# Causal masking of layer 1's diagonal score tiles: moved from a TensorE mask matmul into the VectorE row-max, with the mask table stored in the retired gate buffers

A Trainium2 kernel in raw Bass, reviewed for correctness before it was run.

## The reference

~~~python
import numpy as np
import jax
import jax.numpy as jnp
def _softmax(x, axis=-1):
    return jax.nn.softmax(x, axis=axis)
def _gelu(x):
    return jax.nn.gelu(x, approximate=True)
def _silu(x):
    return jax.nn.silu(x)
def _sigmoid(x):
    return jax.nn.sigmoid(x)
def _layernorm(x, axis=-1, eps=1e-05):
    m = jnp.mean(x, axis=axis, keepdims=True)
    v = jnp.var(x, axis=axis, keepdims=True)
    return (x - m) / jnp.sqrt(v + eps)
def _scatter_add(tgt, idx, src, axis=0):
    return tgt.at[idx].add(src)
def _segment_sum(src, seg, n):
    return jax.ops.segment_sum(src, seg, n)
kernel_name = 'mk_adaln_d2_jaxref_r8_c4432d'
def setup_inputs(seed: int=0):
    np.random.seed(seed)
    _w = jnp.asarray
    def _L0_attn_setup():
        import jax, jax.numpy as jnp
        import numpy as np
        INDIM = 128
        NHEADS = 16
        DK = INDIM // NHEADS
        DV = INDIM // NHEADS
        B, S = (4, 256)
        key = jax.random.key(seed)
        ks = jax.random.split(key, 5)
        x = jax.random.normal(ks[0], (B, S, INDIM), dtype=jnp.float32)
        std_qk = np.sqrt(2.0 / (INDIM + DK)).astype(np.float32)
        std_v = np.sqrt(2.0 / (INDIM + DV)).astype(np.float32)
        Wq = jax.random.normal(ks[1], (NHEADS * DK, INDIM), dtype=jnp.float32) * std_qk
        Wk = jax.random.normal(ks[2], (NHEADS * DK, INDIM), dtype=jnp.float32) * std_qk
        Wv = jax.random.normal(ks[3], (NHEADS * DV, INDIM), dtype=jnp.float32) * std_v
        std_o = np.sqrt(2.0 / (NHEADS * DV + INDIM)).astype(np.float32)
        Wo = jax.random.normal(ks[4], (INDIM, NHEADS * DV), dtype=jnp.float32) * std_o
        bq = jnp.zeros((NHEADS * DK,), jnp.float32)
        bk = jnp.zeros((NHEADS * DK,), jnp.float32)
        bv = jnp.zeros((NHEADS * DV,), jnp.float32)
        bo = jnp.zeros((INDIM,), jnp.float32)
        return {'x': x, 'Wq': Wq, 'bq': bq, 'Wk': Wk, 'bk': bk, 'Wv': Wv, 'bv': bv, 'Wo': Wo, 'bo': bo}
    _L0_attn_in = _L0_attn_setup()
    def _L0_ffn_setup():
        import jax, jax.numpy as jnp
        import numpy as np
        B, S, H = (2, 256, 128)
        N, F, SF, K = (16, 128, 512, 1)
        key = jax.random.key(seed)
        ks = jax.random.split(key, 7)
        std = 0.02
        return {'hidden_states': jax.random.normal(ks[0], (B, S, H), dtype=jnp.float32), 'router_w': jax.random.normal(ks[1], (N, H), dtype=jnp.float32) * std, 'gate_up_proj': jax.random.normal(ks[2], (N, H, 2 * F), dtype=jnp.float32) * std, 'down_proj': jax.random.normal(ks[3], (N, F, H), dtype=jnp.float32) * std, 'shared_gate_w': jax.random.normal(ks[4], (SF, H), dtype=jnp.float32) * std, 'shared_up_w': jax.random.normal(ks[5], (SF, H), dtype=jnp.float32) * std, 'shared_down_w': jax.random.normal(ks[6], (H, SF), dtype=jnp.float32) * std}
    _L0_ffn_in = _L0_ffn_setup()
    _L0_c = _w((lambda *s: np.random.randn(*s).astype(np.float32) * 0.05)(1, 128))
    _L0_wmod = _w((lambda *s: np.random.randn(*s).astype(np.float32) * 0.05)(128, 6 * 128) * 128 ** (-0.5))
    def _L1_attn_setup():
        import jax, jax.numpy as jnp
        import numpy as np
        B, T, C = (4, 256, 128)
        NQ, D = (8, C // 8)
        key = jax.random.key(seed)
        ks = jax.random.split(key, 6)
        s = 0.02
        return {'x': jax.random.normal(ks[0], (B, T, C), dtype=jnp.float32), 'Wk': jax.random.normal(ks[1], (C, D), dtype=jnp.float32) * s, 'Wv': jax.random.normal(ks[2], (C, D), dtype=jnp.float32) * s, 'Wq': jax.random.normal(ks[3], (NQ, C, D), dtype=jnp.float32) * s, 'Wp': jax.random.normal(ks[4], (NQ * D, C), dtype=jnp.float32) * s, 'bp': jnp.zeros((C,), dtype=jnp.float32)}
    _L1_attn_in = _L1_attn_setup()
    def _L1_ffn_setup():
        import jax, jax.numpy as jnp
        import numpy as np
        DIM = 128
        def _reference_tuple_inner(x, W_r, W_k, W_v, mu_r, mu_k):
            B, T, C = x.shape
            x_prev = jnp.concatenate([jnp.zeros((B, 1, C), x.dtype), x[:, :-1, :]], axis=1)
            xr = mu_r * x + (1.0 - mu_r) * x_prev
            xk = mu_k * x + (1.0 - mu_k) * x_prev
            r = jax.nn.sigmoid(jnp.einsum('btc,dc->btd', xr, W_r))
            k = jnp.einsum('btc,dc->btd', xk, W_k)
            k_act = jnp.square(jax.nn.relu(k))
            out = r * jnp.einsum('btc,dc->btd', k_act, W_v)
            new_state = x[:, -1, :]
            return (out, new_state)
        key = jax.random.key(seed)
        ks = jax.random.split(key, 6)
        B, T, C = (8, 256, DIM)
        x = jax.random.normal(ks[0], (B, T, C), dtype=jnp.float32)
        s = 1.0 / np.sqrt(C)
        W_r = jax.random.uniform(ks[1], (C, C), jnp.float32, -s, s)
        W_k = jax.random.uniform(ks[2], (C, C), jnp.float32, -s, s)
        W_v = jax.random.uniform(ks[3], (C, C), jnp.float32, -s, s)
        mu_r = jax.random.uniform(ks[4], (C,), jnp.float32)
        mu_k = jax.random.uniform(ks[5], (C,), jnp.float32)
        return {'x': x, 'W_r': W_r, 'W_k': W_k, 'W_v': W_v, 'mu_r': mu_r, 'mu_k': mu_k}
    _L1_ffn_in = _L1_ffn_setup()
    _L1_c = _w((lambda *s: np.random.randn(*s).astype(np.float32) * 0.05)(1, 128))
    _L1_wmod = _w((lambda *s: np.random.randn(*s).astype(np.float32) * 0.05)(128, 6 * 128) * 128 ** (-0.5))
    _d = {'L0_attn_x': _L0_attn_in['x'], 'L0_attn_Wq': _L0_attn_in['Wq'], 'L0_attn_bq': _L0_attn_in['bq'], 'L0_attn_Wk': _L0_attn_in['Wk'], 'L0_attn_bk': _L0_attn_in['bk'], 'L0_attn_Wv': _L0_attn_in['Wv'], 'L0_attn_bv': _L0_attn_in['bv'], 'L0_attn_Wo': _L0_attn_in['Wo'], 'L0_attn_bo': _L0_attn_in['bo'], 'L0_ffn_router_w': _L0_ffn_in['router_w'], 'L0_ffn_gate_up_proj': _L0_ffn_in['gate_up_proj'], 'L0_ffn_down_proj': _L0_ffn_in['down_proj'], 'L0_ffn_shared_gate_w': _L0_ffn_in['shared_gate_w'], 'L0_ffn_shared_up_w': _L0_ffn_in['shared_up_w'], 'L0_ffn_shared_down_w': _L0_ffn_in['shared_down_w'], 'L0_c': _L0_c, 'L0_wmod': _L0_wmod, 'L1_attn_Wk': _L1_attn_in['Wk'], 'L1_attn_Wv': _L1_attn_in['Wv'], 'L1_attn_Wq': _L1_attn_in['Wq'], 'L1_attn_Wp': _L1_attn_in['Wp'], 'L1_attn_bp': _L1_attn_in['bp'], 'L1_ffn_W_r': _L1_ffn_in['W_r'], 'L1_ffn_W_k': _L1_ffn_in['W_k'], 'L1_ffn_W_v': _L1_ffn_in['W_v'], 'L1_ffn_mu_r': _L1_ffn_in['mu_r'], 'L1_ffn_mu_k': _L1_ffn_in['mu_k'], 'L1_c': _L1_c, 'L1_wmod': _L1_wmod}
    _x0 = _d['L0_attn_x']
    _d['L0_attn_x'] = jax.random.normal(jax.random.fold_in(jax.random.key(seed), 1), (1, 2048, 128), dtype=_x0.dtype)
    del _x0
    return _d
def reference(L0_attn_x, L0_attn_Wq, L0_attn_bq, L0_attn_Wk, L0_attn_bk, L0_attn_Wv, L0_attn_bv, L0_attn_Wo, L0_attn_bo, L0_ffn_router_w, L0_ffn_gate_up_proj, L0_ffn_down_proj, L0_ffn_shared_gate_w, L0_ffn_shared_up_w, L0_ffn_shared_down_w, L0_c, L0_wmod, L1_attn_Wk, L1_attn_Wv, L1_attn_Wq, L1_attn_Wp, L1_attn_bp, L1_ffn_W_r, L1_ffn_W_k, L1_ffn_W_v, L1_ffn_mu_r, L1_ffn_mu_k, L1_c, L1_wmod):
    def _L0_attn_ref(x, Wq, bq, Wk, bk, Wv, bv, Wo, bo):
        import jax, jax.numpy as jnp
        import numpy as np
        INDIM = 128
        NHEADS = 16
        DK = INDIM // NHEADS
        DV = INDIM // NHEADS
        B, S = (4, 256)
        b, s, _ = x.shape
        q = (x @ Wq.T + bq).reshape(b, s, NHEADS, DK)
        k = (x @ Wk.T + bk).reshape(b, s, NHEADS, DK)
        v = (x @ Wv.T + bv).reshape(b, s, NHEADS, DV)
        w = jnp.einsum('bshd,bzhd->bhsz', q, k)
        w = w / jnp.sqrt(jnp.float32(DV))
        w = jax.nn.softmax(w, axis=-1)
        vw = jnp.einsum('bhsz,bzhd->bshd', w, v)
        vw = vw.reshape(b, s, NHEADS * DV)
        out = vw @ Wo.T + bo
        return out
    def _L0_ffn_ref(hidden_states, router_w, gate_up_proj, down_proj, shared_gate_w, shared_up_w, shared_down_w):
        import jax, jax.numpy as jnp
        import numpy as np
        B, S, H = (2, 256, 128)
        N, F, SF, K = (16, 128, 512, 1)
        b, s, h = hidden_states.shape
        hidden = hidden_states.reshape(-1, h)
        t = hidden.shape[0]
        logits = hidden @ router_w.T
        top_vals, top_idx = jax.lax.top_k(logits, K)
        scores = jnp.full_like(logits, -jnp.inf)
        scores = scores.at[jnp.arange(t)[:, None], top_idx].set(top_vals)
        scores = jax.nn.sigmoid(scores.astype(jnp.float32)).astype(hidden.dtype)
        routed_in = hidden[None, :, :] * scores.T[:, :, None]
        gate_up = jnp.einsum('nth,nhf->ntf', routed_in, gate_up_proj)
        gate, up = jnp.split(gate_up, 2, axis=-1)
        routed_out = jnp.einsum('ntf,nfh->nth', up * jax.nn.silu(gate), down_proj)
        expert_sum = routed_out.sum(axis=0)
        shared = jax.nn.silu(hidden @ shared_gate_w.T) * (hidden @ shared_up_w.T) @ shared_down_w.T
        return (shared + expert_sum).reshape(b, s, h)
    def _L1_attn_ref(x, Wk, Wv, Wq, Wp, bp):
        import jax, jax.numpy as jnp
        import numpy as np
        B, T, C = (4, 256, 128)
        NQ, D = (8, C // 8)
        b, t, c = x.shape
        scale = c ** (-0.5)
        k = x @ Wk
        v = x @ Wv
        q = jnp.einsum('btc,qcd->bqtd', x, Wq)
        wei = jnp.einsum('bqtd,bsd->bqts', q, k) * scale
        causal = jnp.tril(jnp.ones((t, t), dtype=bool))
        wei = jnp.where(causal, wei, -jnp.inf)
        wei = jax.nn.softmax(wei, axis=-1)
        out = jnp.einsum('bqts,bsd->btqd', wei, v)
        out = out.reshape(b, t, -1)
        return out @ Wp + bp
    def _L1_ffn_ref(x, W_r, W_k, W_v, mu_r, mu_k):
        import jax, jax.numpy as jnp
        import numpy as np
        DIM = 128
        def _reference_tuple_inner(x, W_r, W_k, W_v, mu_r, mu_k):
            B, T, C = x.shape
            x_prev = jnp.concatenate([jnp.zeros((B, 1, C), x.dtype), x[:, :-1, :]], axis=1)
            xr = mu_r * x + (1.0 - mu_r) * x_prev
            xk = mu_k * x + (1.0 - mu_k) * x_prev
            r = jax.nn.sigmoid(jnp.einsum('btc,dc->btd', xr, W_r))
            k = jnp.einsum('btc,dc->btd', xk, W_k)
            k_act = jnp.square(jax.nn.relu(k))
            out = r * jnp.einsum('btc,dc->btd', k_act, W_v)
            new_state = x[:, -1, :]
            return (out, new_state)
        return _reference_tuple_inner(x, W_r, W_k, W_v, mu_r, mu_k)[0]
    x = L0_attn_x
    mod = (_silu(L0_c) @ L0_wmod).reshape(L0_c.shape[0], 6, 1, -1)
    sa, ca, ga, sb, cb, gb = (mod[:, 0], mod[:, 1], mod[:, 2], mod[:, 3], mod[:, 4], mod[:, 5])
    ga = (2 * (ga >= 0) - 1) * jnp.maximum(jnp.abs(ga), 0.25)
    gb = (2 * (gb >= 0) - 1) * jnp.maximum(jnp.abs(gb), 0.25)
    h = _layernorm(x, axis=-1) * (1 + ca) + sa
    x = x + ga * _L0_attn_ref(h, L0_attn_Wq, L0_attn_bq, L0_attn_Wk, L0_attn_bk, L0_attn_Wv, L0_attn_bv, L0_attn_Wo, L0_attn_bo)
    h = _layernorm(x, axis=-1) * (1 + cb) + sb
    x = x + gb * _L0_ffn_ref(h, L0_ffn_router_w, L0_ffn_gate_up_proj, L0_ffn_down_proj, L0_ffn_shared_gate_w, L0_ffn_shared_up_w, L0_ffn_shared_down_w)
    mod = (_silu(L1_c) @ L1_wmod).reshape(L1_c.shape[0], 6, 1, -1)
    sa, ca, ga, sb, cb, gb = (mod[:, 0], mod[:, 1], mod[:, 2], mod[:, 3], mod[:, 4], mod[:, 5])
    ga = (2 * (ga >= 0) - 1) * jnp.maximum(jnp.abs(ga), 0.25)
    gb = (2 * (gb >= 0) - 1) * jnp.maximum(jnp.abs(gb), 0.25)
    h = _layernorm(x, axis=-1) * (1 + ca) + sa
    x = x + ga * _L1_attn_ref(h, L1_attn_Wk, L1_attn_Wv, L1_attn_Wq, L1_attn_Wp, L1_attn_bp)
    h = _layernorm(x, axis=-1) * (1 + cb) + sb
    x = x + gb * _L1_ffn_ref(h, L1_ffn_W_r, L1_ffn_W_k, L1_ffn_W_v, L1_ffn_mu_r, L1_ffn_mu_k)
    return x
_drawn_inputs = setup_inputs
def setup_inputs(seed=0):
    import zlib
    import numpy as np
    out = dict(_drawn_inputs(seed))
    spreads = {'L0_attn_bq': (0.0, 0.8),
     'L0_attn_bk': (0.0, 2.0),
     'L0_attn_bv': (0.0, 0.344),
     'L0_attn_bo': (0.0, 0.325),
     'L1_attn_bp': (0.0, 1.227)}
    factors = {'L0_ffn_router_w': 8.0,
     'L0_ffn_gate_up_proj': 8.0,
     'L0_ffn_down_proj': 8.0,
     'L0_ffn_shared_gate_w': 8.0,
     'L0_ffn_shared_up_w': 8.0,
     'L0_ffn_shared_down_w': 8.0,
     'L1_attn_Wk': 8.0,
     'L1_attn_Wv': 8.0,
     'L1_attn_Wq': 8.0,
     'L1_attn_Wp': 8.0,
     'L1_ffn_W_r': 8.0,
     'L1_ffn_W_k': 2.967,
     'L1_ffn_W_v': 2.759,
     'L1_ffn_mu_r': 8.0,
     'L1_ffn_mu_k': 4.663}
    for name, (base, spread) in spreads.items():
        noise = np.random.default_rng([zlib.crc32(name.encode()), seed]).standard_normal(out[name].shape)
        drawn = base * np.exp(spread * noise) if base else spread * noise
        out[name] = jnp.asarray(drawn.astype(out[name].dtype))
    for name, factor in factors.items():
        out[name] = (out[name] * factor).astype(out[name].dtype)
    return out
~~~

## The kernel before

This version passed the check below.

Parts that the change does not touch are left out, as marked.

~~~python
import concourse.bass as bass
from concourse import mybir
from contextlib import ExitStack
F32 = mybir.dt.float32
BF16 = mybir.dt.bfloat16
F16 = mybir.dt.float16
U32 = mybir.dt.uint32
I32 = mybir.dt.int32
ALU = mybir.AluOpType
ACT = mybir.ActivationFunctionType
AX = mybir.AxisListType
S = 2048
CH = 512
EPS = 1e-5
NEG = -1e30
LEAD = {(L, u): 5 if L == 0 or u == 7 else 4 if u > 4 else 3 for L, n in ((0, 16), (1, 8)) for u in range(n)}
MOST = (3, 5)
LAG = 1
STORED = (16 * 7, 16 * 5)
LOADED = {"k": 64, "q": 64, "k1": 32, "q1": 32}
LEVEL = 4096.0
PARTS = {("k", c): 2 for c in range(4)} | {("q", 0): 2}
PICKED = (("k", 0), ("q", 0))
PART_OF = {"k": (0, 1, 0), "q": (0, 0, 1)}
GROUPS = ((0, 12, 0, 28), (12, 16, 28, 20))
NT = 48
SLOTS = (16, 8)
UNITS = ([(c, q) for c in range(4) for q in range(4)], [(c, q) for c in range(4) for q in range(2)])
DCOLS = (8, 16)
QUADS = (4, 2)
STEPS0 = 256
PO = {n: i + 1 for i, n in enumerate(("ones", "ex", "mh", "id0", "id", "h0", "va", "cst0", "cst", "idb", "mq0", "mq",
                                      "it0", "it1", "ub0", "xp0", "ub"))}
SCALED = {n: i + 1 for i, n in enumerate(("wo", "bo", "bp", "wp", "wvv", "dn"))}
def kts(L, u):
    return 16 if L == 0 else 4 * (UNITS[1][u][0] + 1)
def first_col(L, u, kt):
    return 0 if L == 0 else max(0, 128 * (kt - 4 * UNITS[1][u][0]))
def score_tiles(L, u):
    if L == 0:
        pairs = [(qt, kb) for kb in range(4) for qt in range(4)] if u == 0 else [(qt, kb) for qt in range(4) for kb in range(4)]
        return [(qt, pair, kb) for qt, kb in pairs for pair in (1, 0)]
    return [(qt, pair, kb) for qt in range(4) for kb in range(UNITS[1][u][0] + 1) for pair in range(2)]
class Plan:
    def __init__(self):
        self.order, self.turn, self.used, self.over, self.full, self.fills = [], {}, {}, {}, {}, {}
        self.slot, self.split_eng, self.xh_prev, self.pv = {}, {}, {}, {}
        self.wide, self.masks = set(), {}
        self.xb = self.pvs = self.s_next = self.t_next = self.tails = 0
        self.xh_key = [None, None]
        self.n_eng = {"dv": 0, "po": 0}
        self.gate, self.piece = {}, {}
    def stage(self, *a):
        self.order.append(a)
# ... lines 55 to 74 left out
    def project(self, kind, c, bank, half=None):
        self.slot[kind, c] = len(self.slot)
        self.take((kind, c), bank)
        self.stage("project", kind, c, half)
# ... lines 79 to 82 left out
def make_plan():
    P = Plan()
# ... lines 85 to 100 left out
    def at(step, *fns, book=later):
        for fn in fns:
            book.setdefault(step, []).append(fn)
    def at_side(step, *fns):
        at(step, *fns, book=light)
    def beside(key, *a):
# ... lines 107 to 132 left out
    def route(s, c, wait=3):
# ... lines 134 to 136 left out
        at(s + wait + 1, lambda: beside("logits", c))
        at_side(s + wait + 1.5, lambda: P.stage("top", c))
        at_side(s + wait + 2, lambda: P.stage("prep", c))
    def sort(s, g):
        t0, t1 = GROUPS[g][:2]
# ... lines 142 to 175 left out
    def shared_pieces(s, c, apart):
# ... lines 177 to 180 left out
        for half in range(2):
            for bl in range(4):
                pieces += [lambda a=(c, bl, half): gate(*a), lambda a=(c, bl, half): beside("lift", *a)]
            pieces += [lambda j=j: beside("lower", c, j) for j in (2 * half, 2 * half + 1)]
        for i, piece in enumerate(pieces):
            at(s + int(i * apart), piece)
    def setup1(s, c):
        def accept():
# ... lines 189 to 201 left out
        def values():
            beside("v1", c)
            P.stage("v1_copy", c)
        at_side(s, accept)
        at_side(s + 1, lambda: P.norm(2, c))
        late = int(c < 3)
        at(s + 2 + late, turn)
        at(s + 3 + late, rows)
        at(s + 4 + late, values)
    def mix(s, c):
        def turn():
            P.turn_h(3, c, P.next_t())
            at_side(now[0] + 1, lambda: P.stage("mix_x", c))
            at(now[0] + 2, lambda: beside("mix_k", c), lambda: beside("mix_r", c), book=after)
            at(now[0] + 4, lambda: beside("mix_v", c), book=after)
        at_side(s + 1, lambda: P.stage("stats", 3, c))
        at_side(s + 3, lambda: P.norm(3, c))
        at(s + 5, turn, book=after)
    def after_chunk(L, c, t):
        if L == 1:
            mix(t, c)
        elif c < 2:
            route(t + 5, c)
            shared_pieces(t + 10, c, 2.5)
        elif c == 2:
            route(t + 2, 2)
            s = sort(t + 8, 0)
            s = experts(s, 0, 1)
            for i, wait in enumerate((0, 2, 5)):
                at_side(s + wait, lambda i=i: P.stage("gather", i))
            setup1(s + 3, 0)
            setup1(s + 5, 1)
            shared(s + 4, 2, 1)
            setup1(s + 9, 2)
        else:
            route(t + 1, 3, 2)
            shared(t + 5, 3, 1)
            s = sort(t + 5, 1)
            s = experts(s, 1, 0.6)
            at_side(s, lambda: P.stage("gather", 3))
            setup1(s + 3, 3)
    P.stage("silu")
    P.stage("stats", 0, 0)
    P.take(("mod", 0), "T2")
    P.stage("mod", 0)
# ... lines 247 to 515 left out
def adaln_two_layers(nc, A, out):
    ctx = ExitStack()
    P = make_plan()
    order, turn = P.order, P.turn
    with ctx:
        def sb(name, shape, dt=F32):
            return ctx.enter_context(nc.sbuf_tensor(name, shape, dt))
        def pb(name, shape):
            return ctx.enter_context(nc.psum_tensor(name, shape, F32))
        def sem(name):
            return ctx.enter_context(nc.semaphore(name))
# ... lines 527 to 530 left out
        Wg = sb("Wg", [128, 16 * 384])
        cst = sb("cst", [2, S], F16)
        Va = sb("Va", [128, 16, 16, 9])
        Vf = sb("Vf", [128, 8192])
# ... lines 535 to 538 left out
        PT = [sb(f"PT{i}", [128, 1024]) for i in range(4)]
# ... lines 540 to 544 left out
        rs = sb("rs", [128, 16])
        mh = sb("mh", [128, 4])
        Os = sb("Os", [128, 2, CH])
        rl = sb("rl", [128, 2, 16])
        vw = sb("vw", [128, 2, 4, 128])
        vwT = sb("vwT", [128, 2, CH])
        om = sb("om", [128, 2, 16, 9])
        mx = sb("mx", [128, 2, 16, 4])
        nm = sb("nm", [128, 4, 16])
        nr = sb("nr", [128, 4, 16])
        n3 = sb("n3", [128, 4, 4, 4, 2], F16)
        nrow = sb("nrow", [8, 2, CH], F16)
        ex = sb("ex", [128, 2])
        wsq = sb("wsq", [128, 2, 2])
        wto = sb("wto", [128, 2, 2])
        wra = sb("wra", [128, 2, 2])
        wrc = sb("wrc", [128, 2])
        sc = sb("sc", [128, 2, 2])
        squares = sb("squares", [128, 2, 128], BF16)
        idf = sb("idf", [128, 128])
        idb = sb("idb", [128, 128], F16)
        mq = sb("mq", [128, 128], BF16)
        onesf = sb("onesf", [128, 128])
        wqT, wkT, wvT, woT = (sb(n, [128, 128]) for n in ("wqT", "wkT", "wvT", "woT"))
        bq, bk, bqs, bks, bv = (sb(n, [128, 1]) for n in ("bq", "bk", "bqs", "bks", "bv"))
        gates = sb("gates", [128, 3, 256])
        bvb, boB, bpB = (sb(n, [128, 128]) for n in ("bvb", "boB", "bpB"))
        rwT = sb("rwT", [128, 16])
        XP = sb("XP", [128, 16, 128])
        OH = sb("OH", [128, 16, 16])
        OHb = sb("OHb", [128, 16, 16], BF16)
        Ub = sb("Ub", [128, 128], BF16)
        onesb = sb("onesb", [128, 128], BF16)
        LT = sb("LT", [128, 16, 16])
        iti = sb("iti", [128, 33], I32)
        itf = sb("itf", [128, 33])
        k128 = sb("k128", [128, 16])
        posu = sb("posu", [128, 16], U32)
        idxu = sb("idxu", [128, NT], U32)
        sgT, suT = sb("sgT", [128, CH]), sb("suT", [128, CH])
# ... lines 585 to 605 left out
        wm = sb("wm", [128, 4])
        Sb = {r: pb(r, [128, 2, CH]) for r in ("S0", "S1")}
        BANK = {r: pb(r, [128, CH])[:, :] for r in ("T0", "T1", "T2", "O")}
        for r in Sb:
            BANK.update({r: Sb[r][:, 0, :], r + "a": Sb[r][:, 0, :], r + "b": Sb[r][:, 1, :]})
        Ob = BANK["O"]
        sorted_x = [nc.dram_tensor(f"sorted_x{g}", [GROUPS[g][3] * 128, 128], F32).ap() for g in range(2)]
        sorted_y = [nc.dram_tensor(f"sorted_y{g}", [GROUPS[g][3] * 128, 128], F32).ap() for g in range(2)]
        scratch = {n: nc.dram_tensor(f"rows_{n}", [3, 16 if n == "k1" else 128, S], F16).ap() for n in ("q", "k", "q1", "k1")}
        sorted_x3, sorted_y3 = ([v.rearrange("(i p) n -> p i n", p=128) for v in w] for w in (sorted_x, sorted_y))
        XPf = XP[:, :, :].rearrange("p t n -> p (t n)")
        wm_sb = [XPf[:, 128:896], XPf[:, 896:1664]]
        cb = XPf[:, 1664:1920].rearrange("p (i n) -> p i n", i=2)
        gt = vw[:, :, :, :].rearrange("p a g n -> p (a g n)")
        gf = gB[:, :, :].rearrange("p g n -> p (g n)")
        XS = Vf[:, 0:3584].rearrange("p (i n) -> p i n", n=128)
        ams = [Vf[:, 3584 + CH * i:3584 + CH * i + CH] for i in range(4)]
        bsg, bt = Vf[:, 5632:5632 + CH], Vf[:, 6144:6144 + CH]
        pick = Vf[:, 0:256].bitcast(F16).rearrange("p (k s m) -> p k s m", k=2, s=2)
        hS, tS, acS = ([Vf[:, 6656 + 512 * k + 256 * i:6656 + 512 * k + 256 * i + 256] for i in range(2)] for k in range(3))
        Kf = Ks[:, :, :].rearrange("p a n -> p (a n)")
        mt = Wg[:, 0:10 * CH].rearrange("p (a n) -> p a n", n=CH)
        Wt = ([Wg[:, 384 * i:384 * i + 384] for i in range(SLOTS[0])],
              [Kf[:, 768 * i:768 * i + 768].bitcast(F32) for i in range(SLOTS[1])])
        til, sta, end, s128, posf, ef = (kv[:, a:a + n] for a, n in ((448, 16), (464, 16), (480, 16), (496, 16), (512, 12), (528, 28)))
        cmp_ = kv[:, 0:256].rearrange("p (n k) -> p n k", n=16)
        F_SPLIT = {0: PT[0][:, 0:CH], 1: PT[0][:, CH:], 2: Os[:, 0, :]}
        def split_memory(kind, c):
            n = P.slot[kind, c]
            rows = 16 if kind == "k1" else 128
            if n < 3:
                return n, 0, F_SPLIT[n][0:rows], PT[1 + n][0:rows, 0:512].bitcast(F16).rearrange("p (s n) -> p s n", s=2)
            first = 3 if n % 2 else 4
            return 3 + n % 2, (n - first) // 2, qf[0:rows, n % 2, :], q3[0:rows, n % 2, :, :]
        bank_full = {b: sem(f"full_{b}") for b in BANK}
        bank_free = {b: sem(f"free_{b}") for b in BANK}
        dv_own, po_own = sem("dv_own"), sem("po_own")
        po_const, dv_const, late_made = sem("po_const"), sem("dv_const"), sem("late_made")
        ld_x = [sem(f"ld_x{c}") for c in range(4)]
        ld_c, ld_wa, ld_w0, ld_v, ld_wm, ld_w1 = (sem(f"ld_{n}") for n in ("c", "wa", "w0", "v", "wm", "w1"))
# ... lines 646 to 665 left out
        y_stored = [sem("y_stored0"), sem("y_stored1")]
        prepared, gated = sem("prepared"), sem("gated")
        y_gathered = [sem(f"y_gathered{c}") for c in range(4)]
        mix_x_act, mix_xk, mix_xr, mix_kk, mix_out, stored = (
# ... lines 670 to 712 left out
        def pe_program(e):
# ... lines 714 to 720 left out
            def done(key):
                b, n = turn[key]
                pe.wait_ge(bank_free[b], n + 1)
            def rows_in(c, quad, kb):
                for kind, chunk in (("k", kb), ("q", c)):
                    if chunk == 0 and quad == 0:
                        done(("pick", kind))
                    else:
                        pe.wait_ge(rows_loaded[kind, chunk, int(quad > 0 and (kind, chunk) in PARTS)], LOADED[kind])
            for name, *a in order:
                if name == "mod":
# ... lines 732 to 757 left out
                elif name == "keep_busy":
                    n, b, uses = a
                    for other, m in uses:
                        pe.wait_ge(bank_free[other], m)
                    pe.wait_ge(po_const, PO["ones"])
                    for _ in range(n):
                        e.matmul(BANK[b][:, 0:128], onesb[:, :], onesb[:, :], start=True, stop=True)
# ... lines 765 to 775 left out
                elif name == "turn":
                    s, c = a
                    bank, full = opened(("turn", s, c))
                    pe.wait_ge(ln_normed[s], c + 1)
                    pe.wait_ge(po_const, PO["id"])
                    for j in range(4):
                        m = e.transpose(bank[:, 128 * j:128 * j + 128], x_hat(s, 4 * c + j), idf[:, :])
# ... lines 783 to 797 left out
                elif name == "pick_high":
                    pe.wait_ge(picks_made, 6)
                    for k, kind in enumerate(("k", "q")):
                        pe.wait_ge(high_part, P.slot[kind, 0] + 1)
                        bank, _ = opened(("pick", kind))
                        e.matmul(bank, pick[:, k, 0, :], split_memory(kind, 0)[3][:, 0, :], start=True, stop=False)
                elif name == "pick":
                    (kind,) = a
                    bank, full = opened(("pick", kind))
                    k = int(kind == "q")
                    pe.wait_ge(low_parts["dv"], P.split_eng[kind, 0][1])
                    e.matmul(bank, pick[:, k, 1, :], split_memory(kind, 0)[3][:, 1, :], start=False, stop=True).then_inc(full, 1)
                elif name == "values":
                    (c,) = a
# ... lines 812 to 825 left out
                elif name == "s":
                    L, u, qt, pair, kb = a
                    c, quad = UNITS[L][u]
                    _, full = opened(("s",) + tuple(a))
                    two = Sb[turn[("s",) + tuple(a)][0]]
                    q0 = CH * c + 128 * qt
                    if L == 0:
                        rows_in(c, quad, kb)
                        for i in range(2):
                            r0 = 64 * pair + 32 * i
                            m = e.matmul(two[:, i, :], Qs[r0:r0 + 24, quad, q0:q0 + 128], Ks[r0:r0 + 24, quad, CH * kb:CH * kb + CH], start=True,
                                         stop=True, tile_position=(r0, 0))
                    else:
                        pe.wait_ge(rows_loaded["k1", kb, 0], LOADED["k1"])
                        pe.wait_ge(rows_loaded["q1", c, 0], LOADED["q1"])
                        n = CH if kb < c else 128 * (qt + 1)
                        for i in range(2):
                            r0 = 64 * i
                            m = e.matmul(two[:, i, 0:n], Q1[r0:r0 + 48, 2 * quad + pair, q0:q0 + 128], K1[r0:r0 + 48, CH * kb:CH * kb + n], start=True,
                                         stop=True, tile_position=(r0, 0))
                        if kb == c:
                            pe.wait_ge(po_const, PO["mq"])
                            for i in range(2):
                                m = e.matmul(two[:, i, n - 128:n], idb[:, :], mq[:, :], start=False, stop=True, skip_group_check=True)
                    m.then_inc(full, 1)
                elif name == "neg_turn":
                    L, u = a
                    U = global_unit(L, u)
                    bank, full = opened(("neg", L, u))
                    pe.wait_ge(neg_parts, global_unit(L, u) + 1)
                    pe.wait_ge(po_const, PO["idb"])
                    half = bank.bitcast(F16)
                    for qt in range(4):
                        m = e.transpose(half[0:8, 128 * qt:128 * qt + 128], n3[:, U % 4, qt, :, :].rearrange("p h s -> p (h s)"), idb[:, :])
                    m.then_inc(full, 1)
                elif name == "st":
                    L, j, u, kt, pair, which = a
                    c, quad = UNITS[L][u]
                    wide = (L, j, pair) in P.wide
                    U = global_unit(L, u)
                    pe.wait_ge(shift_in[U % 4], 64 * (U // 4 + 1))
                    lo = first_col(L, u, kt)
# ... lines 868 to 889 left out
                elif name == "pv":
                    L, j, u, kt, halves = a
                    c, quad = UNITS[L][u]
                    if kt == 0:
                        opened(("o", L, u))
                    done(("v" if L == 0 else "v1", kt // 4))
                    lo, hi = max(first_col(L, u, kt), 256 * halves[0]), 256 * (halves[-1] + 1)
                    if L == 0:
                        pe.wait_ge(po_const, PO["va"])
                    d1 = DCOLS[L] + 1
                    last = (L, u) == (1, 7) and kt > 12
# ... lines 901 to 973 left out
                elif name == "up":
# ... lines 975 to 978 left out
                    two = Sb[turn["up", c, bl][0]]
                    e.matmul(two[:, 0, :], sgT[:, 128 * bl:128 * bl + 128], hc(c), start=True, stop=True).then_inc(gate_made, 1)
                    e.matmul(two[:, 1, :], suT[:, 128 * bl:128 * bl + 128], hc(c), start=True, stop=True).then_inc(full, 1)
                elif name in ("gate", "lift"):
                    c, bl, half = a
# ... lines 984 to 988 left out
                elif name == "lower":
                    c, j = a
                    bank, full = opened(("lower", c, j))
                    pe.wait_ge(po_scaled, SCALED["dn"])
                    pe.wait_ge(gated, P.piece[c, 3, j // 2])
                    for bl in range(4):
                        m = e.matmul(bank[:, 0:128], ams[bl][:, 128 * j:128 * j + 128], sdT[:, bl, :], start=bl == 0, stop=bl == 3)
# ... lines 996 to 1007 left out
                elif name == "rank":
# ... lines 1009 to 1012 left out
                    pe.wait_ge(one_hot, t1 // 4)
                    pe.wait_ge(po_const, PO["ub"])
                    m = e.matmul(bank[:, 0:n], Ub[:, :], OHb[:, t0:t1, :].rearrange("p t n -> p (t n)"), start=True, stop=True)
                    for t in range(t0, t1 - 1):
# ... lines 1017 to 1069 left out
        def dv_program(e):
# ... lines 1071 to 1084 left out
            dv.settle()
            dv.wait_ge(po_const, PO["id"])
            heads = idf[:, :].rearrange("p (d two h) -> p h two d", two=2, h=8)[:, 0:2]
            for k, kind in enumerate(("k", "q")):
# ... lines 1089 to 1092 left out
            for name, *a in order:
# ... lines 1094 to 1120 left out
                elif name == "range":
                    (l,) = a
                    bank, free = filled(("range", l))
                    e.tensor_scalar(wto[:, l, :], bank[:, 0:2], 1e-30, None, ALU.max).then_inc(free, 1)
                    done(("range", l))
                    dv.tick(e.reciprocal(wrc[:, l:l + 1], wto[:, l, 0:1]))
# ... lines 1127 to 1201 left out
                        bank, free = filled(("tail", part, j))
                        dv.wait_ge(mix_x_act, 6 + 2 * j + 2)
                        for i, share, made in ((1, 2, mix_xk), (0, 3, free)):
                            v = tile(mt[:, 5 + i, :], j)
                            e.scalar_tensor_tensor(v, bank[:, 0:128], mm[:, share:share + 1], v, ALU.mult, ALU.add).then_inc(made, 1)
                    elif part == "mix_v":
                        bank, free = filled(("tail", part, j))
                        done(("tail", "mix_r", j))
                        v = tile(mt[:, 9, :], j)
                        e.scalar_tensor_tensor(v, tile(mt[:, 8, :], j), 1.0, bank[:, 0:128], ALU.add, ALU.mult).then_inc(free, 1)
                        done(("tail", part, j))
                        e.tensor_tensor(xs[:, t, :], xs[:, t, :], v, ALU.add).then_inc(mix_out, 1)
                elif name == "s":
                    L, u, qt, pair, kb = a
                    _, free = filled(("s",) + tuple(a))
                    two = Sb[turn[("s",) + tuple(a)][0]]
                    n = CH if L == 0 or kb < UNITS[1][u][0] else 128 * (qt + 1)
                    h0 = 4 * qt + 2 * pair
                    e.tensor_reduce(mx[:, u % 2, h0:h0 + 2, kb], two[:, :, 0:n], AX.X, ALU.max).then_inc(free, 1)
                elif name == "neg":
                    L, u = a
                    done(("s", L, u) + score_tiles(L, u)[-1])
                    nk = 4 if L == 0 else UNITS[1][u][0] + 1
                    U = global_unit(L, u)
                    if U >= 4:
                        dv.wait_ge(neg_parts, U - 3)
                    e.tensor_reduce(nm[:, U % 4, :], mx[:, u % 2, :, 0:nk], AX.X, ALU.max, negate=True).then_inc(neg_max, 1)
                elif name == "o_turn":
                    L, u = a
                    c, quad = UNITS[L][u]
                    if L == 0:
                        done(("o_turn", L, u))
                        e.reciprocal(rl[:, u % 2, :], om[:, u % 2, :, 8]).then_inc(inverse, 1)
                        continue
                    bank, free = filled(("o_turn", L, u))
                    Mq = bank.rearrange("p (x w) -> p x w", w=32)
                    dv.wait_ge(vw_made, 16)
# ... lines 1239 to 1254 left out
                elif name == "top":
# ... lines 1256 to 1258 left out
                    done(("logits", c))
                    dv.tick(e.tensor_reduce(lm[:, ts], lg, AX.X, ALU.max))
                    dv.settle()
                    dv.tick(e.tensor_tensor(eq, lg, b4(lm[:, ts].unsqueeze(2)), ALU.is_equal))
                    dv.settle()
                    dv.wait_ge(late_made, 2)
                    dv.tick(e.tensor_tensor(wv_, eq, b4(desc[:, :].unsqueeze(1)), ALU.mult))
                    dv.settle()
# ... lines 1267 to 1271 left out
                elif name == "up":
# ... lines 1273 to 1282 left out
                    _, free = filled(("up", c, bl))
                    e.tensor_tensor(ams[bl], two[:, 1, :], bt, ALU.mult).then_inc(free, 1)
                elif name == "lower":
                    c, j = a
# ... lines 1287 to 1294 left out
                elif name == "place":
# ... lines 1296 to 1301 left out
                    if part == 0:
                        dv.wait_ge(late_made, 4)
                        done(("rank", g))
                        dv.tick(e.tensor_tensor(cmp_, sq(tot.unsqueeze(2)), sq(k128[:, :].unsqueeze(1)), ALU.is_gt))
# ... lines 1306 to 1337 left out
                elif name == "m1":
# ... lines 1339 to 1346 left out
                    _, free = filled(("m1", g, p))
                    e.tensor_tensor(acS[p % 2], two[:, 1, 0:256], tv, ALU.mult).then_inc(free, 1)
                elif name == "accept":
                    (c,) = a
# ... lines 1351 to 1356 left out
                elif name == "v1_copy":
                    (c,) = a
                    bank, free = filled(("v1", c))
                    dv.wait_ge(late_made, 1)
                    e.tensor_copy(V1[:, four(c), 0:16], bank.rearrange("p (t n) -> p t n", t=4)[:, :, 0:16]).then_inc(free, 1)
                elif name == "mix_x":
# ... lines 1363 to 1385 left out
        def ac_program(e):
# ... lines 1387 to 1401 left out
            for name, *a in order:
# ... lines 1403 to 1452 left out
                elif name == "neg_turn":
                    L, u = a
                    bank, free = filled(("neg", L, u))
                    U = global_unit(L, u)
# ... lines 1457 to 1459 left out
                elif name == "st":
                    L, j, u, kt, pair, which = a
                    J = step_no(L, j)
# ... lines 1463 to 1474 left out
                elif name == "tail":
# ... lines 1476 to 1484 left out
                    elif part == "turn":
                        bank, _ = filled(("tail", part, j))
                        done(("mix_v", 1))
                        ac.wait_ge(mix_out, 2)
                        ac.wait_ge(late_made, 4)
                        for i in range(2):
                            e.activation(tile(mt[:, 6 - i, :], j), bank[:, 1:129], ACT.Identity, bias=mc[:, 1, 2:3],
# ... lines 1492 to 1501 left out
                elif name == "os":
                    L, u = a
                    U = global_unit(L, u)
# ... lines 1505 to 1551 left out
                elif name == "gate":
                    bank, free = filled((name,) + tuple(a))
                    if P.piece[tuple(a)] > 1:
                        ac.wait_ge(gated, P.piece[tuple(a)] - 1)
                    e.activation(gates[:, 0, :], bank[:, 0:256], ACT.Tanh, scale=0.5)
                    e.activation(gates[:, 1, :], bank[:, 0:256], ACT.Copy).then_inc(free, 1)
                elif name == "lift":
                    bank, free = filled((name,) + tuple(a))
                    e.activation(gates[:, 2, :], bank[:, 0:256], ACT.Copy).then_inc(free, 1)
                elif name == "m0":
                    g, p = a
# ... lines 1563 to 1576 left out
                elif name == "mix_x":
# ... lines 1578 to 1582 left out
                    if c >= 2:
                        done(("mix_v", c - 2))
                        ac.wait_ge(mix_out, c - 1)
                    ac.wait_ge(late_made, 4)
                    ac.wait_ge(po_const, PO["h0"])
                    done(("m2", 0, GROUPS[0][3] // 2 - 1))
                    e.activation(mt[:, s + 1, :], hc(c), ACT.Copy, scale=muk[:, 0:1]).then_inc(mix_x_act, 1)
# ... lines 1590 to 1598 left out
        def po_program(e):
# ... lines 1600 to 1607 left out
            e.memset(ex[:, 0:1], 0.25)
            e.memset(ex[:, 1:2], -0.25).then_inc(po_const, 1)
            e.memset(mh[:, :], -0.5).then_inc(po_const, 1)
            e.memset(idf[:, :], 0.0).then_inc(po_const, 1)
            po.wait_ge(po_const, PO["id0"])
            e.affine_select(out=idf[:, :], in_=idf[:, :], compare_op=ALU.not_equal, fill=1.0, base=0, pattern=[[-1, 128]],
                            channel_multiplier=1).then_inc(po_const, 1)
            e.memset(hT[:, 0:1], 0.0).then_inc(po_const, 1)
            e.memset(Va[:, :, :, 8:9], 1.0).then_inc(po_const, 1)
            e.memset(cst[:, :].bitcast(U32), 0x3C003C00).then_inc(po_const, 1)
            po.wait_ge(po_const, PO["cst0"])
            e.memset(cst[0:1, :].bitcast(U32), 0x6C006C00).then_inc(po_const, 1)
            for name, *a in order:
                if name == "stats":
# ... lines 1622 to 1625 left out
                    po.settle()
                    po.wait_ge(po_const, PO["mh"])
                    e.tensor_tensor(rs[:, ts], ve[:, ts], mh[:, :], ALU.pow).then_inc(ln_scale[s], 1)
                elif name == "split":
                    kind, c = a
# ... lines 1631 to 1635 left out
                elif name == "range":
                    (l,) = a
                    po.wait_ge(ranges_ready, l + 1)
                    po.wait_ge(po_const, PO["ex"])
                    po.tick(e.tensor_tensor(sc[:, l, :], wra[:, l, :], ex[:, :], ALU.pow))
                    po.settle()
                    m = e.tensor_scalar(sc[:, l, 1:2], sc[:, l, 1:2], (8.0 ** -0.5, 128.0 ** -0.5)[l], None, ALU.mult)
                    if l == 0:
                        po.tick(m)
                        po.settle()
                        po.wait_ge(ld_w0, 64)
                        for i, (to, b) in enumerate(((bks, bk), (bqs, bq))):
                            m = e.tensor_tensor(to[:, :], b[:, :], sc[:, 0, i:i + 1], ALU.mult)
                    m.then_inc(scales_made, 1)
                elif name == "st" and (a[0], a[1], a[4]) in P.masks and 1 in a[5]:
                    L, j, u, kt, pair, _ = a
                    for i in range(2):
                        done(("st", L, j, 2 * pair if (L, j, pair) in P.wide else 2 * pair + i))
                    lo = first_col(L, u, kt)
                    both = PT[(2 * j + pair) % 4][:, :].rearrange("p (i n) -> p i n", i=2)[:, :, lo:lo + 128]
                    e.affine_select(out=both, in_=both, compare_op=ALU.is_ge, fill=0.0, base=0, pattern=[[0, 2], [1, 128]],
                                    channel_multiplier=-1).then_inc(masked, 1)
                elif name == "tail" and a[0] == "y":
                    j = a[1]
                    t = slice(12 + j, 13 + j)
                    po.wait_ge(ln_stats[3], 3 + j + 1)
                    po.tick(e.tensor_scalar(ve[:, t], mv[:, t, 1], EPS, None, ALU.add))
                    po.settle()
                    e.tensor_tensor(rs[:, t], ve[:, t], mh[:, 0:1], ALU.pow).then_inc(ln_scale[3], 1)
                elif name == "constants":
                    po.wait_ge(po_const, PO["id"])
                    e.tensor_copy(idb[:, :], idf[:, :]).then_inc(po_const, 1)
                elif name == "late_pool":
                    e.memset(mq[:, :], 0.0).then_inc(po_const, 1)
                    po.wait_ge(po_const, PO["mq0"])
                    e.affine_select(out=mq[:, :], in_=mq[:, :], compare_op=ALU.is_ge, fill=NEG, base=0, pattern=[[-1, 128]],
                                    channel_multiplier=1).then_inc(po_const, 1)
                    e.iota(iti[:, 0:32], [[1, 32]], base=0, channel_multiplier=0).then_inc(po_const, 1)
                    e.iota(iti[:, 32:33], [[1, 1]], base=0, channel_multiplier=1).then_inc(po_const, 1)
                    e.memset(Ub[:, :], 1.0).then_inc(po_const, 1)
                    e.memset(XP[:, 0, :], 0.0).then_inc(po_const, 1)
                    po.wait_ge(po_const, PO["xp0"])
                    e.affine_select(out=Ub[:, :], in_=Ub[:, :], compare_op=ALU.is_gt, fill=0.0, base=0, pattern=[[1, 128]],
                                    channel_multiplier=-1).then_inc(po_const, 1)
                    for g in range(2):
                        e.dma_start(sorted_x3[g], XP[:, 0:1, :].to_broadcast([128, GROUPS[g][3], 128])).then_inc(zero_x, 16)
                elif name == "late_constants":
                    e.memset(V1[:, :, :], 1.0).then_inc(late_made, 1)
                    for n in range(16):
                        m = e.memset(desc[:, n:n + 1], float(16 - n))
                    m.then_inc(late_made, 1)
                    po.wait_ge(po_const, PO["ub"])
                    po.tick(e.memset(LT[:, :, :], 1.0))
                    e.tensor_copy(itf[:, :], iti[:, :]).then_inc(late_made, 1)
                    po.wait_ge(late_made, 3)
                    e.tensor_scalar(k128[:, :], itf[:, 0:16], 128.0, None, ALU.mult)
                    po.settle()
                    e.affine_select(out=LT[:, :, :], in_=LT[:, :, :], compare_op=ALU.is_gt, fill=0.0, base=0, pattern=[[1, 16], [-1, 16]],
                                    channel_multiplier=0)
                    po.wait_ge(ld_w1, LD_W1)
                    e.tensor_scalar(omr[:, :], mur[:, :], -1.0, 1.0, ALU.mult, ALU.add)
                    po.tick(e.tensor_scalar(omk[:, :], muk[:, :], -1.0, 1.0, ALU.mult, ALU.add))
                    po.settle()
                    done(("mod", 1))
                    for i, share in enumerate((muk, mur, omk, omr)):
                        m = e.tensor_tensor(mm[:, i:i + 1], share[:, :], mc[:, 1, 3:4], ALU.mult)
                    m.then_inc(late_made, 1)
                elif name == "broadcast":
                    po.wait_ge(silu_done, 1)
# ... lines 1705 to 1710 left out
                elif name == "gate_values":
                    done(("gates",))
                    sign, size = gt[:, 0:CH], gt[:, CH:]
                    po.tick(e.tensor_scalar(sign, gf, 0.0, 2.0, ALU.is_ge, ALU.mult))
                    po.settle()
                    po.tick(e.tensor_scalar(sign, sign, -1.0, None, ALU.add))
                    po.settle()
                    po.tick(e.tensor_tensor(size, sign, gf, ALU.mult))
                    po.settle()
                    po.tick(e.tensor_scalar(size, size, 0.25, None, ALU.max))
                    po.settle()
                    po.tick(e.tensor_tensor(gf, sign, size, ALU.mult))
# ... lines 1723 to 1745 left out
                elif name == "neg":
                    L, u = a
                    po.wait_ge(neg_max, global_unit(L, u) + 1)
                    U = global_unit(L, u)
# ... lines 1750 to 1799 left out
                elif name == "lift":
# ... lines 1801 to 1808 left out
                    po.settle()
                    e.tensor_tensor(ams[bl][:, 256 * half:256 * half + 256], tanh, lift, ALU.mult).then_inc(gated, 1)
                elif name == "scatter":
                    g, t = a
# ... lines 1813 to 1836 left out
        def sp_program(e):
# ... lines 1838 to 1853 left out
            for name, *a in order:
# ... lines 1855 to 1884 left out
                elif name == "constants":
                    sp.wait_ge(po_const, PO["cst"])
                    done(("pick", "k"))
                    for g in range(4):
                        e.dma_start(Ks[32 * g + 24:32 * g + 26, :, :], cst[:, :].unsqueeze(1).to_broadcast([2, 4, S])).then_inc(ones_in, 16)
                elif name == "wmod_loads":
                    e.dma_start(wm_sb[0][:, 256:768], A["L0_wmod"][:, 256:768]).then_inc(ld_wm, 16)
                    e.dma_start(wm_sb[1][:, 0:768], A["L1_wmod"]).then_inc(ld_wm, 16)
                elif name == "late_loads":
                    for dst, src in late_loads():
                        e.dma_start(dst, src).then_inc(ld_w1, 16)
                    for i in range(2):
                        e.dma_start(K1[64 * i + 48:64 * i + 50, :], cst[:, :]).then_inc(ld_w1, 16)
                elif name == "neg_turn":
                    L, u = a
                    U = global_unit(L, u)
# ... lines 1901 to 1952 left out
_TURNED = ('L0_attn_Wq', 'L0_attn_Wk', 'L0_attn_Wv', 'L0_attn_Wo', 'L0_ffn_router_w', 'L0_ffn_shared_gate_w',
           'L0_ffn_shared_up_w', 'L0_ffn_shared_down_w', 'L1_ffn_W_r', 'L1_ffn_W_k', 'L1_ffn_W_v')
def kernel(**inputs):
# ... lines 1956 to 1964 left out
    for name in given:
# ... lines 1966 to 1972 left out
        args[name] = nc.dram_tensor(f"in_{name}", a.shape, _mybir.dt.from_np(a.dtype), kind="ExternalInput").ap()
    o = nc.dram_tensor("out_0", (1, 2048, 128), _mybir.dt.float32, kind="ExternalOutput").ap()
# ... lines 1975 to 1978 left out
~~~

## The change

In layer 1 the row maxima of the diagonal score tiles were made causal by two extra matmuls per tile that added an upper-triangular −1e30 table in PSUM. The change removes those matmuls and the `mq` table. VectorE now adds a [128, 512] bf16 mask and takes the maximum in one `tensor_tensor_reduce` per score plane. The mask, and the elementwise output that nobody reads, live in `gates`, which is idle once the shared expert's last piece is done, so no SBUF is added and TensorE does less work.

~~~diff
--- before.py
+++ after.py
@@ -28,9 +28,9 @@
 UNITS = ([(c, q) for c in range(4) for q in range(4)], [(c, q) for c in range(4) for q in range(2)])
 DCOLS = (8, 16)
 QUADS = (4, 2)
 STEPS0 = 256
-PO = {n: i + 1 for i, n in enumerate(("ones", "ex", "mh", "id0", "id", "h0", "va", "cst0", "cst", "idb", "mq0", "mq",
+PO = {n: i + 1 for i, n in enumerate(("ones", "ex", "mh", "id0", "id", "h0", "va", "cst0", "cst", "idb",
                                       "it0", "it1", "ub0", "xp0", "ub"))}
 SCALED = {n: i + 1 for i, n in enumerate(("wo", "bo", "bp", "wp", "wvv", "dn"))}
 def kts(L, u):
     return 16 if L == 0 else 4 * (UNITS[1][u][0] + 1)
@@ -224,8 +224,9 @@
             route(t + 5, c)
             shared_pieces(t + 10, c, 2.5)
         elif c == 2:
             route(t + 2, 2)
+            at_side(t + 8, lambda: P.stage("triangle"))
             s = sort(t + 8, 0)
             s = experts(s, 0, 1)
             for i, wait in enumerate((0, 2, 5)):
                 at_side(s + wait, lambda i=i: P.stage("gather", i))
@@ -562,9 +563,8 @@
         sc = sb("sc", [128, 2, 2])
         squares = sb("squares", [128, 2, 128], BF16)
         idf = sb("idf", [128, 128])
         idb = sb("idb", [128, 128], F16)
-        mq = sb("mq", [128, 128], BF16)
         onesf = sb("onesf", [128, 128])
         wqT, wkT, wvT, woT = (sb(n, [128, 128]) for n in ("wqT", "wkT", "wvT", "woT"))
         bq, bk, bqs, bks, bv = (sb(n, [128, 1]) for n in ("bq", "bk", "bqs", "bks", "bv"))
         gates = sb("gates", [128, 3, 256])
@@ -620,8 +620,9 @@
         gf = gB[:, :, :].rearrange("p g n -> p (g n)")
         XS = Vf[:, 0:3584].rearrange("p (i n) -> p i n", n=128)
         ams = [Vf[:, 3584 + CH * i:3584 + CH * i + CH] for i in range(4)]
         bsg, bt = Vf[:, 5632:5632 + CH], Vf[:, 6144:6144 + CH]
+        triangle, unread = (gates[:, i, :].bitcast(BF16) for i in range(2))
         pick = Vf[:, 0:256].bitcast(F16).rearrange("p (k s m) -> p k s m", k=2, s=2)
         hS, tS, acS = ([Vf[:, 6656 + 512 * k + 256 * i:6656 + 512 * k + 256 * i + 256] for i in range(2)] for k in range(3))
         Kf = Ks[:, :, :].rearrange("p a n -> p (a n)")
         mt = Wg[:, 0:10 * CH].rearrange("p (a n) -> p a n", n=CH)
@@ -842,12 +843,8 @@
                         for i in range(2):
                             r0 = 64 * i
                             m = e.matmul(two[:, i, 0:n], Q1[r0:r0 + 48, 2 * quad + pair, q0:q0 + 128], K1[r0:r0 + 48, CH * kb:CH * kb + n], start=True,
                                          stop=True, tile_position=(r0, 0))
-                        if kb == c:
-                            pe.wait_ge(po_const, PO["mq"])
-                            for i in range(2):
-                                m = e.matmul(two[:, i, n - 128:n], idb[:, :], mq[:, :], start=False, stop=True, skip_group_check=True)
                     m.then_inc(full, 1)
                 elif name == "neg_turn":
                     L, u = a
                     U = global_unit(L, u)
@@ -1216,8 +1213,15 @@
                     _, free = filled(("s",) + tuple(a))
                     two = Sb[turn[("s",) + tuple(a)][0]]
                     n = CH if L == 0 or kb < UNITS[1][u][0] else 128 * (qt + 1)
                     h0 = 4 * qt + 2 * pair
+                    if L == 1 and kb == UNITS[1][u][0]:
+                        dv.wait_ge(late_made, 5)
+                        for i in range(2):
+                            m = e.tensor_tensor_reduce(unread[:, 0:n], two[:, i, 0:n], triangle[:, CH - n:CH], 1.0, -3.0e38, ALU.add, ALU.max,
+                                                       mx[:, u % 2, h0 + i, kb:kb + 1])
+                        m.then_inc(free, 1)
+                        continue
                     e.tensor_reduce(mx[:, u % 2, h0:h0 + 2, kb], two[:, :, 0:n], AX.X, ALU.max).then_inc(free, 1)
                 elif name == "neg":
                     L, u = a
                     done(("s", L, u) + score_tiles(L, u)[-1])
@@ -1665,12 +1669,8 @@
                 elif name == "constants":
                     po.wait_ge(po_const, PO["id"])
                     e.tensor_copy(idb[:, :], idf[:, :]).then_inc(po_const, 1)
                 elif name == "late_pool":
-                    e.memset(mq[:, :], 0.0).then_inc(po_const, 1)
-                    po.wait_ge(po_const, PO["mq0"])
-                    e.affine_select(out=mq[:, :], in_=mq[:, :], compare_op=ALU.is_ge, fill=NEG, base=0, pattern=[[-1, 128]],
-                                    channel_multiplier=1).then_inc(po_const, 1)
                     e.iota(iti[:, 0:32], [[1, 32]], base=0, channel_multiplier=0).then_inc(po_const, 1)
                     e.iota(iti[:, 32:33], [[1, 1]], base=0, channel_multiplier=1).then_inc(po_const, 1)
                     e.memset(Ub[:, :], 1.0).then_inc(po_const, 1)
                     e.memset(XP[:, 0, :], 0.0).then_inc(po_const, 1)
@@ -1678,8 +1678,14 @@
                     e.affine_select(out=Ub[:, :], in_=Ub[:, :], compare_op=ALU.is_gt, fill=0.0, base=0, pattern=[[1, 128]],
                                     channel_multiplier=-1).then_inc(po_const, 1)
                     for g in range(2):
                         e.dma_start(sorted_x3[g], XP[:, 0:1, :].to_broadcast([128, GROUPS[g][3], 128])).then_inc(zero_x, 16)
+                elif name == "triangle":
+                    po.wait_ge(gated, len(P.piece))
+                    po.tick(e.memset(triangle[:, :], 0.0))
+                    po.settle()
+                    e.affine_select(out=triangle[:, CH - 128:CH], in_=triangle[:, CH - 128:CH], compare_op=ALU.is_ge, fill=NEG, base=0,
+                                    pattern=[[-1, 128]], channel_multiplier=1).then_inc(late_made, 1)
                 elif name == "late_constants":
                     e.memset(V1[:, :, :], 1.0).then_inc(late_made, 1)
                     for n in range(16):
                         m = e.memset(desc[:, n:n + 1], float(16 - n))
~~~

## The check

The check is the build for the chip, then a run in the instruction-level simulator with its race detector on. The run must end, and the outputs must be finite and agree with the reference within bounds. The ways it can end:

A. it passes
B. a data race: two accesses to the same memory (SBUF, PSUM or DRAM) that nothing orders, a PSUM bank conflict among them
C. a semaphore race: a wait that different increments can meet, or an increment or clear that is not ordered with a wait and can change what the wait sees
D. deadlock or hang: instructions wait on each other for ever, whether the build finds the cycle, the simulator stops, or the run times out
E. NaN or inf turns up in an output or on the way
F. wrong values: finite, but they differ from the reference by more than the check allows
G. a read of memory that was never written or still holds another tile's data, or an access out of bounds
H. the build refuses the kernel: no space, an operand or instruction that the hardware rules do not allow, or a check of the builder such as low-precision accumulation
I. the chip stops the program with an error

## The review, before the run

**Renumbered `po_const`.** `PO` loses "mq0" and "mq", and `late_pool` loses exactly the two instructions that incremented for them. After "idb" the order is iota, iota, `Ub` memset, `XP` memset, `Ub` select, which matches it0, it1, ub0, xp0, ub. PE's wait on `PO["mq"]` goes with its only visible reader. `neg_turn` still waits for `PO["idb"]` itself. Safe.

**`late_made`.** `late_constants` makes increments 1 to 4 and `triangle` makes the fifth, all on Pool. `top` for the early chunks already needs value 2, so `late_constants` should precede `triangle` in the order. Existing waits for 1 to 4 keep their meaning. Safe.

**Reuse of `gates`.** ACT writes the three planes in `gate` and `lift`, and Pool's `lift` reads them and increments `gated`. `po.wait_ge(gated, len(P.piece))` therefore covers the last Pool read and, through it, the ACT writes. DVE touches `triangle` and `unread` only after `late_made` reaches 5. That orders the cross-engine reuse.

**Deadlock.** The wait needs every `lift` ahead of `triangle` in Pool's order. Chunk 1's pieces start at t+10. There are 20 of them, 2.5 steps apart, so the last is at t+57. Layer 0 spends 64 steps per chunk, so chunk 2's `triangle` comes near t+72. The waits of chunks 2 and 3 go through `up`, whose DVE product increments a bank semaphore and not `gated`. `P.piece` should then hold 16 entries. Part of the planner is hidden, so a small risk stays. Layer 1 scores follow `setup1`, well after `triangle`.

**Mask geometry.** Columns 0 to 383 are zero. Columns 384 to 511 keep zero where p − i ≥ 0 and take NEG elsewhere, as `mq` did. With n = 128·(qt+1), `triangle[:, CH - n:CH]` puts the triangle on the tile's last 128 columns. Each row keeps its diagonal key, so the maximum is finite. The seed −3.0e38 fits fp32 and lies below every score. `mx[:, u % 2, h0 + i, kb:kb + 1]` fills the same two cells as before.

**Numerics.** The discarded elementwise output is bf16, while the maximum goes to fp32 `mx`. Even a rounded maximum would only change a softmax shift, which cancels. The exponentials are masked separately by Pool's `affine_select` in "st".

**PSUM.** One input is in PSUM and the other in SBUF, which obeys the limit of one PSUM tensor input (the Trainium skill, "PSUM — Partial Sum Buffer"). `free` is incremented once per tile, on the second reduction, so PE cannot reopen the pair while the first plane is still being read. `neg` waits for the last tile's `free`, which covers the earlier `mx` writes in queue order.

**Least trusted place.** Both reductions write `unread[:, 0:n]` back to back with no `settle` between them. Layer 1's chunk 0 consists only of diagonal tiles, so this repeats tile after tile. It is a same-engine write after write that nothing reads. VectorE's queue is strict FIFO, and the hazard measured in the Trainium skill, "VectorE: DVE Perf Modes", is a read after a write. The values are therefore safe. However, this kernel does wait between two overlapping Pool memsets of `cst` (`po.wait_ge(po_const, PO["cst0"])`). A detector that demands order for same-engine overwrites would stop here.

**Build.** `tensor_tensor_reduce` is used nowhere else in the visible code. The argument order (scale, seed, op0, op1, accumulator) looks deliberate. A bf16 main output beside an fp32 accumulator might meet a precision check, but the folding operation is a maximum and not a sum.

Chances: A 0.50, B 0.28, C 0.02, D 0.05, E 0.01, F 0.04, G 0.01, H 0.08, I 0.01.

Forecast: A

## The result

The version failed with a data race.

~~~text
RaceCondition: Single-core race (core 0)
WRITE(gates) without proper synchronization with prior op WRITE(gates) which is DVE instruction #769, but this WRITE is only synchronized with DVE instructions through #760.
Prior Instruction I-11126 : DVE TENSOR_TENSOR_REDUCE_ADD_MAX wait:S[late_made]>=5 out=[dt.bfloat16@gates_set+512:[[1536, 128], [1, 128]], dt.float32@mx_set:[[128, 128], [1, 1]]] in=[dt.float32@S1_set:[[1024, 128], [1, 128]], dt.bfloat16@gates_set+384:[[1536, 128], [1, 128]], -300000000000000000000000000000000000000, 1] isa_opcode=174 verify=True op_name=TENSOR_TENSOR_REDUCE_ADD_MAX rd1_en=True subdim=0 shape=CustomDveShape.TTSS imm2=0.0 row=1 perf_max=0 stateful=False 
Current Instruction I-11127 : DVE TENSOR_TENSOR_REDUCE_ADD_MAX out=[dt.bfloat16@gates_set+512:[[1536, 128], [1, 128]], dt.float32@mx_set+4:[[128, 128], [1, 1]]] in=[dt.float32@S1_set+512:[[1024, 128], [1, 128]], dt.bfloat16@gates_set+384:[[1536, 128], [1, 128]], -300000000000000000000000000000000000000, 1] isa_opcode=174 verify=True op_name=TENSOR_TENSOR_REDUCE_ADD_MAX rd1_en=True subdim=0 shape=CustomDveShape.TTSS imm2=0.0 row=1 perf_max=0 stateful=False 
~~~

## The repair

A later version passed the same check. Against the failing version:

~~~diff
--- before.py
+++ after.py
@@ -615,19 +615,19 @@
         sorted_x3, sorted_y3 = ([v.rearrange("(i p) n -> p i n", p=128) for v in w] for w in (sorted_x, sorted_y))
         XPf = XP[:, :, :].rearrange("p t n -> p (t n)")
         wm_sb = [XPf[:, 128:896], XPf[:, 896:1664]]
         cb = XPf[:, 1664:1920].rearrange("p (i n) -> p i n", i=2)
         gt = vw[:, :, :, :].rearrange("p a g n -> p (a g n)")
         gf = gB[:, :, :].rearrange("p g n -> p (g n)")
         XS = Vf[:, 0:3584].rearrange("p (i n) -> p i n", n=128)
         ams = [Vf[:, 3584 + CH * i:3584 + CH * i + CH] for i in range(4)]
         bsg, bt = Vf[:, 5632:5632 + CH], Vf[:, 6144:6144 + CH]
-        triangle, unread = (gates[:, i, :].bitcast(BF16) for i in range(2))
+        triangle = gates[:, 0, :].bitcast(BF16)
         pick = Vf[:, 0:256].bitcast(F16).rearrange("p (k s m) -> p k s m", k=2, s=2)
         hS, tS, acS = ([Vf[:, 6656 + 512 * k + 256 * i:6656 + 512 * k + 256 * i + 256] for i in range(2)] for k in range(3))
         Kf = Ks[:, :, :].rearrange("p a n -> p (a n)")
         mt = Wg[:, 0:10 * CH].rearrange("p (a n) -> p a n", n=CH)
         Wt = ([Wg[:, 384 * i:384 * i + 384] for i in range(SLOTS[0])],
               [Kf[:, 768 * i:768 * i + 768].bitcast(F32) for i in range(SLOTS[1])])
         til, sta, end, s128, posf, ef = (kv[:, a:a + n] for a, n in ((448, 16), (464, 16), (480, 16), (496, 16), (512, 12), (528, 28)))
         cmp_ = kv[:, 0:256].rearrange("p (n k) -> p n k", n=16)
         F_SPLIT = {0: PT[0][:, 0:CH], 1: PT[0][:, CH:], 2: Os[:, 0, :]}
@@ -1211,19 +1211,19 @@
                 elif name == "s":
                     L, u, qt, pair, kb = a
                     _, free = filled(("s",) + tuple(a))
                     two = Sb[turn[("s",) + tuple(a)][0]]
                     n = CH if L == 0 or kb < UNITS[1][u][0] else 128 * (qt + 1)
                     h0 = 4 * qt + 2 * pair
                     if L == 1 and kb == UNITS[1][u][0]:
                         dv.wait_ge(late_made, 5)
                         for i in range(2):
-                            m = e.tensor_tensor_reduce(unread[:, 0:n], two[:, i, 0:n], triangle[:, CH - n:CH], 1.0, -3.0e38, ALU.add, ALU.max,
+                            m = e.tensor_tensor_reduce(two[:, i, 0:n], two[:, i, 0:n], triangle[:, CH - n:CH], 1.0, -3.0e38, ALU.add, ALU.max,
                                                        mx[:, u % 2, h0 + i, kb:kb + 1])
                         m.then_inc(free, 1)
                         continue
                     e.tensor_reduce(mx[:, u % 2, h0:h0 + 2, kb], two[:, :, 0:n], AX.X, ALU.max).then_inc(free, 1)
                 elif name == "neg":
                     L, u = a
                     done(("s", L, u) + score_tiles(L, u)[-1])
                     nk = 4 if L == 0 else UNITS[1][u][0] + 1
                     U = global_unit(L, u)
~~~

## Which parts matter

Each of these was run through the same check:

- only the part of the repair at lines 1220 to 1220 (from `m = e.tensor_tensor_reduce(unread[:, 0:n], two[:, i, 0:n], triangle[:,`) of the failing version: passed the check

## Why

The fault is in the new branch of `dv_program` for layer 1's diagonal score tiles. The loop `for i in range(2):` issues two `tensor_tensor_reduce` instructions, and both name the same elementwise output, `unread[:, 0:n]`. The operands that depend on `i` are the PSUM plane `two[:, i, 0:n]` and the maximum's cell `mx[:, u % 2, h0 + i, kb:kb + 1]`. The discarded output does not depend on `i`, so the second instruction overwrites exactly the bytes of the first.

No semaphore orders the two writes. Between them there is no `dv.settle()`, `done(...)` or `dv.wait_ge(...)`, and the first instruction carries no increment: `m.then_inc(free, 1)` comes after the loop, on the second one only. The tool's text agrees. The prior instruction, I-11126, shows `wait:S[late_made]>=5`, while the current one, I-11127, shows no wait. The detector does not count the engine's queue order as synchronisation. For it, the later write is only known to follow DVE instructions through #760, and the earlier write is #769.

The operands place the failure.
- `gates_set+512` with a row of 1536 bf16 elements is `gates[:, 1, :]`, which is `unread`: 256 fp32 elements are 512 bf16 elements.
- `gates_set+384` with 128 columns is `triangle[:, CH - n:CH]` with n = 128, so qt = 0.
- `mx` is 2·16·4 = 128 elements per partition. The outputs at offset 0 and offset 4 are heads 0 and 1 with u % 2 = 0, pair = 0 and kb = 0.
- A diagonal tile with kb = 0 belongs to chunk 0, and there the even unit is u = 0.

In `score_tiles(1, 0)` this is the first tile. The race is thus between i = 0 and i = 1 of the first tile that takes the new branch. The two `mx` cells differ, the two score planes differ, and `triangle` is only read, so `unread` is the only conflict.

The repair that matters is line 1220 of the failing version, where `unread[:, 0:n]` becomes `two[:, i, 0:n]`. Run alone, this line passed the check. Each reduction now writes its masked scores back over the plane it has just read, so the two outputs of a tile lie in different planes. Across tiles, as far as the visible code shows, the pair is used again only after VectorE has raised `free`, TensorE has waited for it and written new scores, and VectorE has waited in `filled`. The common scratch write is gone, so this removes the unordered overlap and does not merely quiet the detector. The masked scores left in PSUM have no reader in the visible code.

The other changed line, which drops `unread` from the definition beside `triangle`, only deletes a name no longer used. The run of line 1220 alone shows that it plays no part.

Other cures are not run. A `dv.tick` on the first reduction and a `dv.settle()` before the second should order these two writes at the cost of a wait. A separate scratch plane per `i` would part these two instructions, but consecutive tiles would then share the planes. If those tiles belong to one unit and use different score pairs, no line of the branch orders them either. The evidence does not show which races the detector would have reported after this first one.

## On a chip

Nothing shown says it would do harm: the contested bytes have no visible reader, so the order in which the two writes land cannot reach `mx` or an output. The Trainium skill's page "VectorE: DVE Perf Modes" reports a measured same-engine stale-data hazard for a read after a write, and no run above tried this write after write on a chip.

## The review in hindsight

The review found the cause and named it as the least trusted place, yet chose A and gave B 0.28. No run contradicts "It is a same-engine write after write that nothing reads. VectorE's queue is strict FIFO, and the hazard measured … is a read after a write. The values are therefore safe." This answers whether the numbers come out right. The question that decides the check is whether a semaphore orders two writes to the same bytes. The review raised it in its next sentences and named the very stop. What went wrong is the weighing: the safe values counted for more than the missing wait.

The code spoke for that stop, and the review quoted the best witness itself. `po.wait_ge(po_const, PO["cst0"])` stands between two memsets of `cst` on one engine, the second over row 0 of the first, with no read in between. The purpose it suggests is that a same-engine overwrite needs a semaphore, though this one is on Pool and not on VectorE. The change itself waits within its own table too, with `po.tick` and `po.settle()` between the memset and the `affine_select`, but there the second instruction also reads what the first wrote. On VectorE, `top` puts `dv.settle()` between dependent instructions. Against that habit, a loop whose elementwise output does not depend on `i` and which carries no wait inside should have weighed more for B.

The rest stood up as far as the runs go: the repaired version kept the renumbered `po_const`, the `late_made` count, the wait on `gated`, the mask geometry and the seed, and it passed.

## What to carry to other kernels

When an instruction is swapped for one that also has an elementwise output, treat the throwaway buffer as a real write: compare its successive uses, within the loop and across the outer loops, and wherever the bytes overlap look for a semaphore wait that covers the earlier write. Program order on one engine did not satisfy the race detector, even for a write that nobody reads. Writing the unwanted result in place, over an input whose reuse a full/free handshake already guards, passed here without any new wait; check that nothing reads that input afterwards and that the memory allows the write's dtype.
